# Batched cross-attention block with a ternary-weight, quantised feed-forward

A Trainium2 kernel in raw Bass, and a series of changes to it. Each change is traced through the code, then its result is given.

The 32 batches pass through a software pipeline of iterations -2 to 34, each of eight slots, and `JOBS` gives 27 matmul or transpose jobs per iteration with a slot and a batch offset. TensorE writes each job into one of three PSUM `work` banks in rotation; ScalarE or VectorE empties it, and the semaphores `full` and `evacuated`, with values from `uses_until`, tie the two sides together. For V, K and O jobs ScalarE writes an fp16 high part and raises `hi_done`, then VectorE writes the fp16 remainder. GpSimd does further splits and takes `ROUND` off the quantised activations, while the sync queue loads, stores and transposes probabilities through four buffers. VectorE orders its own instructions by a `dve.drain()` at every slot and some inside helpers; ScalarE drains once per iteration and otherwise relies on semaphores that return through other engines.

## The inputs

The reference program's inputs, by name, type and shape:

~~~text
x: float32 [32, 112, 256]
ctx_1024: float32 [32, 375, 256]
fside_Bx16_0: float32 [32, 16]
g_xattn: float32 [1]
g_ffn: float32 [1]
L0_xattn_ln1_w: float32 [256]
L0_xattn_ln1_b: float32 [256]
L0_xattn_ln2_w: float32 [256]
L0_xattn_ln2_b: float32 [256]
L0_xattn_Wq: float32 [256, 1024]
L0_xattn_Wkv: float32 [256, 2048]
L0_xattn_Wout: float32 [1024, 256]
L0_ffn_w1: float32 [1024, 256]
L0_ffn_b1: float32 [1024]
L0_ffn_w2: float32 [256, 1024]
L0_ffn_b2: float32 [256]
~~~

## The kernel

This version passes the check below.

~~~python
import concourse.bass as bass
from concourse import mybir
F32 = mybir.dt.float32
F16 = mybir.dt.float16
ALU = mybir.AluOpType
ACT = mybir.ActivationFunctionType
X = mybir.AxisListType.X
B, SQ, D = 32, 112, 256
SK, H, DH = 375, 16, 64
INNER = H * DH
FF = 1024
P = 128
KC = D // P
IC = INNER // P
TT, TP = 3, SK // 3
KEYS = [(0, P), (P, P), (2 * P, SK - 2 * P)]
PADK = 3 * P
HALF = 512
QPAD = 128
VW = DH + 1
EPS = 1e-5
W_SCALE = 64.0
ROUND = 1.5 * 2 ** 23
QMAX = 127.0
PAIRS = H // 2
SLOTS = PAIRS
LAG = 3
PBUF = 4
JOBS = [
    (0, "V01", 0), (0, "V02", 0), (0, "O0", -1),
    (1, "K0", 1), (1, "Q1", 0), (1, "K1", 1),
    (2, "XT", -2), (2, "V10", 0), (2, "K2", 1), (2, "ZX", 1),
    (3, "F0", -2), (3, "V11", 0), (3, "K3", 1), (3, "O1", -1),
    (4, "F1", -2), (4, "K4", 1), (4, "V12", 0), (4, "HT", -3),
    (5, "WO", -1), (5, "F2", -3),
    (6, "Q0", 1), (6, "K5", 1), (6, "Z0", 2),
    (7, "Z1", 2), (7, "K6", 1), (7, "K7", 1), (7, "V00", 1),
]
WORK_BANKS = 3
assert len(JOBS) % WORK_BANKS == 0
INDEX = {name: n for n, (_, name, _) in enumerate(JOBS)}
FIRST, LAST = -2, B + 2
def bank_of(name):
    return INDEX[name] % WORK_BANKS
def alive(batch):
    return 0 <= batch < B
def is_first(it, n):
    return it == n
def uses_until(it, name):
    j = INDEX[name]
    n = sum(alive(t + off) for t in range(FIRST, it) for m, (_, _, off) in enumerate(JOBS)
            if m % WORK_BANKS == j % WORK_BANKS)
    return n + sum(alive(it + JOBS[m][2]) for m in range(j % WORK_BANKS, j + 1, WORK_BANKS))
def iterations(body, between=None):
    for it in range(FIRST, LAST + 1):
        body(it, it % 2)
        if between and it < 4:
            between(it)
def build(nc, x, ctx, fside, g_x, g_f, ln1w, ln1b, ln2w, ln2b, wq, wkv, wout, w1, b1, w2, b2, out):
    from contextlib import ExitStack
    with ExitStack() as st:
        def sb(name, shape, dt=F32):
            return st.enter_context(nc.sbuf_tensor(name, shape, dt))
        def sem(name):
            return st.enter_context(nc.semaphore(name))
        stage = sb("stage", [P, 12 * INNER])
        wkv_f = stage[:, 0:4 * INNER].rearrange("p (k n) -> p k n", k=KC)
        wq_f = stage[:, 4 * INNER:6 * INNER].rearrange("p (k n) -> p k n", k=KC)
        wout_f = stage[:, 6 * INNER:8 * INNER].rearrange("p (k n) -> p k n", k=IC)
        w1_f = stage[:, 8 * INNER:10 * INNER].rearrange("p (k n) -> p k n", k=KC)
        w2_f = stage[:, 10 * INNER:12 * INNER].rearrange("p (k n) -> p k n", k=FF // P)
        x1_b2 = stage[0:SQ, 0:B * D]
        wkv_h, wkv_l = sb("wkv_h", [P, KC, 2 * INNER], F16), sb("wkv_l", [P, KC, 2 * INNER], F16)
        wq_h, wq_l = sb("wq_h", [P, KC, INNER], F16), sb("wq_l", [P, KC, INNER], F16)
        wout_h, wout_l = sb("wout_h", [P, IC, D], F16), sb("wout_l", [P, IC, D], F16)
        w1_t, w2_t = sb("w1_t", [P, KC, FF], F16), sb("w2_t", [P, FF // P, D], F16)
        ident, ident_h = sb("ident", [P, P]), sb("ident_h", [P, P], F16)
        ones, minus_half, round_col = sb("ones", [P, P]), sb("minus_half", [P, 4]), sb("round_col", [P, 1])
        lnw1, lnb1, lnw2, lnb2 = (sb(n, [P, KC]) for n in ("lnw1", "lnb1", "lnw2", "lnb2"))
        side, side_mul, side_add = (sb(n, [P, B, IC]) for n in ("side", "side_mul", "side_add"))
        gates, tanh_x, tanh_f = sb("gates", [P, 2]), sb("tanh_x", [P, 1]), sb("tanh_f", [P, 1])
        tanh_xs = sb("tanh_xs", [P, 1])
        b1_row, b2_row = sb("b1_row", [SQ, FF]), sb("b2_row", [SQ, D])
        w_abs, w_mean, w_inv = sb("w_abs", [P, 2]), sb("w_mean", [P, 2]), sb("w_inv", [P, 2])
        ctx_in, ctx_n = sb("ctx_in", [TP, TT, D]), sb("ctx_n", [TP, TT, D])
        x_in, x_n = sb("x_in", [SQ, D]), sb("x_n", [SQ, D])
        ctx_bn, ctx_mv, ctx_ve, ctx_rs = sb("ctx_bn", [TP, TT, 6]), sb("ctx_mv", [TP, TT, 2]), sb("ctx_ve", [TP, TT]), sb("ctx_rs", [TP, TT])
        ctx_nm, ctx_nb = sb("ctx_nm", [TP, TT]), sb("ctx_nb", [TP, TT])
        x_bn, x_mv, x_ve, x_rs = sb("x_bn", [SQ, 6]), sb("x_mv", [SQ, 2]), sb("x_ve", [SQ, 1]), sb("x_rs", [SQ, 1])
        x_nm, x_nb = sb("x_nm", [SQ, 1]), sb("x_nb", [SQ, 1])
        zf, zxf = sb("zf", [P, KC, SK]), sb("zxf", [P, KC, SQ])
        z = [sb(f"z{i}", [P, 2, KC, SK], F16) for i in range(2)]
        zx = sb("zx", [P, 2, KC, SQ], F16)
        k_h, k_l = sb("k_h", [P, IC, SK], F16), sb("k_l", [P, IC, SK], F16)
        v_h, v_l = sb("v_h", [P, TT, H, VW], F16), sb("v_l", [P, TT, H, VW], F16)
        q_f = sb("q_f", [P, IC, SQ])
        q_h, q_l = sb("q_h", [P, IC, SQ], F16), sb("q_l", [P, IC, SQ], F16)
        neg_max, row_inv = sb("neg_max", [SQ, 2]), sb("row_inv", [SQ, H])
        prob = sb("prob", [SQ, 2, 2, SK])
        pn = [sb(f"pn{i}", [SQ, 2, 2, PADK], F16) for i in range(PBUF)]
        pt = [sb(f"pt{i}", [P, 2, 2, TT, QPAD], F16) for i in range(PBUF)]
        attn = sb("attn", [SQ, INNER])
        ot_h, ot_l = sb("ot_h", [P, IC, SQ], F16), sb("ot_l", [P, IC, SQ], F16)
        x_res, x1 = sb("x_res", [SQ, D]), sb("x1", [SQ, D])
        x1_bn, x1_mv, x1_ve, x1_c = sb("x1_bn", [SQ, 6]), sb("x1_mv", [SQ, 2]), sb("x1_ve", [SQ, 1]), sb("x1_c", [SQ, 1])
        xc, xr, xq = sb("xc", [SQ, D]), sb("xr", [SQ, D]), sb("xq", [SQ, D], F16)
        amax1, clip1, inv1, qs1, deq1 = (sb(n, [SQ, 1]) for n in ("amax1", "clip1", "inv1", "qs1", "deq1"))
        xqt = sb("xqt", [P, KC, SQ], F16)
        hid, hid_g, hid_r = sb("hid", [SQ, FF]), sb("hid_g", [SQ, FF]), sb("hid_r", [SQ, FF])
        hid_q = sb("hid_q", [SQ, FF], F16)
        ssq, inv_ff, eps_col, g_ms, g_ve, g_rs = (sb(n, [SQ, 1]) for n in ("ssq", "inv_ff", "eps_col", "g_ms", "g_ve", "g_rs"))
        amax2, clip2, inv2, qs2, deq2, deq2t = (sb(n, [SQ, 1]) for n in ("amax2", "clip2", "inv2", "qs2", "deq2", "deq2t"))
        hqt = sb("hqt", [P, FF // P, SQ], F16)
        y = sb("y", [SQ, D])
        ps_s = st.enter_context(nc.psum_tensor("ps_s", [P, 2, HALF], F32))
        ps_o = st.enter_context(nc.psum_tensor("ps_o", [P, 2, HALF], F32))
        work = st.enter_context(nc.psum_tensor("work", [P, WORK_BANKS, HALF], F32))
        wk_in, wv_in, wq_in, wout_in, w1_in, w2_in, ln_in, small_in = (sem(n) for n in ("wk_in", "wv_in", "wq_in", "wout_in", "w1_in", "w2_in", "ln_in", "small_in"))
        ctx_loaded, x_loaded, res_loaded, y_stored = (sem(n) for n in ("ctx_loaded", "x_loaded", "res_loaded", "y_stored"))
        consts_ready, gates_ready, side_ready, abs_ready, abs_summed, mean_ready = (sem(n) for n in (
            "consts_ready", "gates_ready", "side_ready", "abs_ready", "abs_summed", "mean_ready"))
        hi_split, lo_split, tern_rounded, tern_ready = (sem(n) for n in ("hi_split", "lo_split", "tern_rounded", "tern_ready"))
        full = [sem(f"full{b}") for b in range(WORK_BANKS)]
        evacuated = [sem(f"evacuated{b}") for b in range(WORK_BANKS)]
        hi_done = sem("hi_done")
        ctx_stats, ctx_normed, z_ready = (sem(n) for n in ("ctx_stats", "ctx_normed", "z_ready"))
        zx_ready, quant2_ready, scaled2 = sem("zx_ready"), sem("quant2_ready"), sem("scaled2")
        x1_stats, x1_rms, x1_b2_ready, xq_ready, gelu_done, hid_sq, scaled, quant_ready, g_rms, hq_ready = (sem(n) for n in (
            "x1_stats", "x1_rms", "x1_b2_ready", "xq_ready", "gelu_done", "hid_sq", "scaled", "quant_ready", "g_rms", "hq_ready"))
        scored, max_ready, exp_done, p_hi, p_lo, pv_done = (sem(n) for n in (
            "scored", "max_ready", "exp_done", "p_hi", "p_lo", "pv_done"))
        turned = [sem(f"turned{i}") for i in range(PBUF)]
        o_normed, q_ready = sem("o_normed"), sem("q_ready")
        HI_JOBS = [n for _, n, _ in JOBS if n[0] in "VK" or n in ("O0", "O1")]
        def hi_until(it, name):
            off = {n: o for _, n, o in JOBS}
            n = sum(alive(t + off[m]) for t in range(FIRST, it) for m in HI_JOBS)
            return n + sum(alive(it + off[m]) for m in HI_JOBS[:HI_JOBS.index(name) + 1])
        block = st.enter_context(nc.Block())
        @block.sync
        def _(sp):
            def load_ctx(b):
                sp.dma_start(ctx_in[:], ctx[b].rearrange("(t p) d -> p t d", p=TP)).then_inc(ctx_loaded, 16)
            def load_x(b):
                sp.dma_start(x_in[:], x[b]).then_inc(x_loaded, 16)
            load_ctx(0)
            load_x(0)
            for dst, src in ((lnw1, ln1w), (lnb1, ln1b), (lnw2, ln2w), (lnb2, ln2b)):
                sp.dma_start(dst[:], src).then_inc(ln_in, 16)
            wkv_v = wkv.rearrange("(k p) n -> p k n", p=P)
            sp.dma_start(wkv_f[:, :, 0:INNER], wkv_v[:, :, 0:INNER]).then_inc(wk_in, 16)
            sp.dma_start(gates[:, 0:1], g_x.partition_broadcast(P)).then_inc(small_in, 16)
            sp.dma_start(gates[:, 1:2], g_f.partition_broadcast(P)).then_inc(small_in, 16)
            for r in range(2):
                sp.dma_start(side[DH * r:DH * (r + 1)].rearrange("p b c -> p (b c)"),
                             fside[r:r + 1, :].partition_broadcast(DH)).then_inc(small_in, 16)
            sp.dma_start(b1_row[:], b1.partition_broadcast(SQ)).then_inc(small_in, 16)
            sp.dma_start(b2_row[:], b2.partition_broadcast(SQ)).then_inc(small_in, 16)
            sp.dma_start(wq_f, wq.rearrange("(k p) n -> p k n", p=P)).then_inc(wq_in, 16)
            sp.dma_start(wkv_f[:, :, INNER:2 * INNER], wkv_v[:, :, INNER:2 * INNER]).then_inc(wv_in, 16)
            def setup(it):
                if it == -2:
                    sp.dma_start(wout_f, wout.rearrange("(k p) n -> p k n", p=P)).then_inc(wout_in, 16)
                    sp.dma_start(w1_f, w1.rearrange("(k p) n -> p k n", p=P)).then_inc(w1_in, 16)
                    sp.dma_start(w2_f, w2.rearrange("(k p) n -> p k n", p=P)).then_inc(w2_in, 16)
            def turn(b, p):
                g = b * PAIRS + p
                sp.wait_ge(p_lo, g + 1)
                if p >= PBUF or b > 0:
                    sp.wait_ge(pv_done, g + 1 - PBUF)
                sp.dma_start_transpose(pt[p % PBUF][:].rearrange("p a h t q -> p (a h t) q")[:, :, 0:SQ],
                                       pn[p % PBUF][:].rearrange("p a h k -> p (a h k)")).then_inc(turned[p % PBUF], 16)
            def body(it, par):
                for s in range(SLOTS):
                    if s == 0 and alive(it - 1):
                        turn(it - 1, PAIRS - 1)
                    if s > 0 and alive(it):
                        turn(it, s - 1)
                    if s == 0 and alive(it - 1):
                        if it > 1:
                            sp.wait_ge(x1_b2_ready, it - 1)
                        sp.dma_start(x_res[:], x[it - 1]).then_inc(res_loaded, 16)
                    if s == 6 and alive(it + 3):
                        sp.wait_ge(ctx_normed, it + 3)
                        load_ctx(it + 3)
                        load_x(it + 3)
                    if s == 7 and alive(it - 3):
                        sp.wait_ge(evacuated[bank_of("F2")], uses_until(it, "F2"))
                        sp.dma_start(out[it - 3], y[:]).then_inc(y_stored, 16)
            iterations(body, setup)
            sp.wait_ge(y_stored, 16 * B)
        @block.gpsimd
        def _(pool):
            g = nc.gpsimd
            g.memset(minus_half[:], -0.5)
            g.memset(ones[:], 1.0)
            g.memset(round_col[:], ROUND)
            g.memset(ident[:], 0.0)
            g.memset(ident_h[:], 0.0)
            pool.drain()
            for t in (ident, ident_h):
                g.affine_select(out=t[:], in_=t[:], compare_op=ALU.not_equal, fill=1.0, base=0,
                                pattern=[[-1, P]], channel_multiplier=1)
            g.memset(v_h[:, :, :, DH:VW], 1.0)
            g.memset(v_l[:, :, :, DH:VW], 0.0)
            for t in pt:
                g.memset(t[:], 0.0)
            for t in pn:
                i = g.memset(t[:], 0.0)
            i.then_inc(consts_ready, 1)
            pool.drain()
            def setup(it):
                if it != -2:
                    return
                pool.wait_ge(small_in, 16 * 6)
                f = DH ** -0.5
                g.tensor_scalar(side_mul[:], side[:], f / W_SCALE, f / W_SCALE, ALU.mult, ALU.add)
                g.tensor_scalar(side_add[:], side[:], f, 0.0, ALU.mult, ALU.add)
                pool.wait_ge(gates_ready, 1)
                g.tensor_scalar(tanh_xs[:], tanh_x[:], 1.0 / W_SCALE, 0.0, ALU.mult, ALU.add)
                g.tensor_scalar(b2_row[:], b2_row[:], tanh_f[0:SQ, :], 0.0, ALU.mult, ALU.add).then_inc(side_ready, 1)
            def split_p(b, p):
                pool.wait_ge(p_hi, b * PAIRS + p + 1)
                g.tensor_tensor(pn[p % PBUF][:, 1, :, 0:SK], prob[:, p % 2], pn[p % PBUF][:, 0, :, 0:SK],
                                ALU.subtract).then_inc(p_lo, 1)
            def split_q(it, name):
                bank, c = bank_of(name), slice(4 * int(name[1]), 4 * int(name[1]) + 4)
                pool.wait_ge(evacuated[bank], uses_until(it, name))
                g.tensor_copy(q_h[:, c, :], q_f[:, c, :])
                pool.drain()
                g.tensor_tensor(q_l[:, c, :], q_f[:, c, :], q_h[:, c, :], ALU.subtract).then_inc(q_ready, 1)
            def split_zx(it):
                pool.wait_ge(evacuated[bank_of("ZX")], uses_until(it, "ZX"))
                g.tensor_copy(zx[:, 0], zxf[:])
                pool.drain()
                g.tensor_tensor(zx[:, 1], zxf[:], zx[:, 0], ALU.subtract).then_inc(zx_ready, 1)
            def split_z(it, k, zb):
                pool.wait_ge(evacuated[bank_of(f"Z{k}")], uses_until(it, f"Z{k}"))
                g.tensor_copy(zb[:, 0, k], zf[:, k])
                pool.drain()
                g.tensor_tensor(zb[:, 1, k], zf[:, k], zb[:, 0, k], ALU.subtract).then_inc(z_ready, 1)
            def layernorm_apply(b):
                pool.wait_ge(ctx_stats, b + 1)
                g.tensor_tensor(ctx_rs[:], ctx_ve[:], minus_half[0:TP, 0:TT], ALU.pow)
                g.tensor_tensor(x_rs[:], x_ve[:], minus_half[0:SQ, 0:1], ALU.pow)
                pool.drain()
                g.tensor_tensor(ctx_nb[:], ctx_nm[:], ctx_rs[:], ALU.mult)
                g.tensor_tensor(x_nb[:], x_nm[:], x_rs[:], ALU.mult)
                pool.drain()
            def layernorm_write(b):
                for t in range(TT):
                    g.tensor_scalar(ctx_n[:, t, :], ctx_in[:, t, :], ctx_rs[:, t:t + 1], ctx_nb[:, t:t + 1], ALU.mult, ALU.add)
                g.tensor_scalar(x_n[:], x_in[:], x_rs[:], x_nb[:], ALU.mult, ALU.add).then_inc(ctx_normed, 1)
            def body(it, par):
                for s in range(SLOTS):
                    if s == 0 and alive(it - 1):
                        split_p(it - 1, PAIRS - 1)
                    if s > 0 and alive(it):
                        split_p(it, s - 1)
                    if s == 0 and alive(it + 1):
                        split_z(it - 1, 1, z[1 - par])
                    if s == 0 and alive(it - 3):
                        pool.wait_ge(hid_sq, it - 2)
                        g.tensor_scalar(g_ve[:], ssq[:], 1.0 / FF, EPS, ALU.mult, ALU.add)
                        pool.drain()
                        g.tensor_tensor(g_rs[:], g_ve[:], minus_half[0:SQ, 0:1], ALU.pow).then_inc(g_rms, 1)
                    if s == 1 and alive(it - 2):
                        pool.wait_ge(scaled, it - 1)
                        g.tensor_scalar(xq[:], xr[:], -ROUND, 1.0, ALU.add, ALU.mult).then_inc(xq_ready, 1)
                    if s == 1 and alive(it):
                        split_q(it, "Q1")
                    if s == 3 and alive(it + 1):
                        split_zx(it)
                    if s == 3 and alive(it - 3):
                        pool.wait_ge(scaled2, it - 2)
                        g.tensor_scalar(hid_q[:], hid_r[:], -ROUND, 1.0, ALU.add, ALU.mult).then_inc(hq_ready, 1)
                    if s == 4 and alive(it + 2):
                        layernorm_apply(it + 2)
                    if s == 5 and alive(it + 2):
                        layernorm_write(it + 2)
                    if s == 6 and alive(it - 1):
                        pool.wait_ge(x1_stats, it)
                        g.tensor_tensor(x1_c[:], x1_ve[:], minus_half[0:SQ, 0:1], ALU.pow).then_inc(x1_rms, 1)
                    if s == 6 and alive(it + 1):
                        split_q(it, "Q0")
                    if s == 7 and alive(it + 2):
                        split_z(it, 0, z[par])
                    if s == 7 and alive(it - 1):
                        g.tensor_tensor(x1_b2[:, bass.ds((it - 1) * D, D)], x1[:], b2_row[:], ALU.add).then_inc(x1_b2_ready, 1)
            iterations(body, setup)
        @block.scalar
        def _(act):
            a = nc.scalar
            def split_hi(loaded, w, hi_part):
                act.wait_ge(loaded, 16)
                a.activation(hi_part, w, ACT.Identity, scale=W_SCALE).then_inc(hi_split, 1)
            split_hi(wk_in, wkv_f[:, :, 0:INNER], wkv_h[:, :, 0:INNER])
            act.wait_ge(ln_in, 16 * 4)
            def setup(it):
                if it == -2:
                    split_hi(wq_in, wq_f, wq_h[:])
                    act.wait_ge(small_in, 16 * 6)
                    a.activation(tanh_x[:], gates[:, 0:1], ACT.Tanh)
                    a.activation(tanh_f[:], gates[:, 1:2], ACT.Tanh).then_inc(gates_ready, 1)
                    split_hi(wv_in, wkv_f[:, :, INNER:2 * INNER], wkv_h[:, :, INNER:2 * INNER])
            def hi(it, name, dst, src):
                b = bank_of(name)
                act.wait_ge(full[b], uses_until(it, name))
                a.activation(dst, src, ACT.Identity, scale=1.0 / W_SCALE if name[0] in "VK" else 1.0).then_inc(hi_done, 1)
            def job(it, name, b):
                bank = bank_of(name)
                if name[0] == "V":
                    half, t = int(name[1]), int(name[2])
                    r = slice(0, KEYS[t][1])
                    hi(it, name, v_h[r, t, half * 8:half * 8 + 8, 0:DH], work[r, bank, :].rearrange("p (h d) -> p h d", d=DH))
                if name[0] == "K":
                    hi(it, name, k_h[:, int(name[1]), :], work[:, bank, 0:SK])
                if name[0] == "O":
                    c = 4 * int(name[1])
                    hi(it, name, ot_h[:, c:c + 4, :], work[:, bank, 0:4 * SQ].rearrange("p (c q) -> p c q", c=4))
                if name[0] == "Q":
                    act.wait_ge(full[bank], uses_until(it, name))
                    for m in range(4):
                        c = 4 * int(name[1]) + m
                        mul, add = (t[:].rearrange("p b c -> p (b c)")[:, bass.ds(b * IC + c, 1)] for t in (side_mul, side_add))
                        i = a.activation(q_f[:, c, :], work[:, bank, m * SQ:(m + 1) * SQ], ACT.Identity, bias=add, scale=mul)
                    i.then_inc(evacuated[bank], 1)
                if name in ("Z0", "Z1"):
                    c = int(name[1])
                    act.wait_ge(full[bank], uses_until(it, name))
                    a.activation(zf[:, c, :], work[:, bank, 0:SK], ACT.Identity, bias=lnb1[:, c:c + 1],
                                 scale=lnw1[:, c:c + 1]).then_inc(evacuated[bank], 1)
                if name == "ZX":
                    act.wait_ge(full[bank], uses_until(it, name))
                    for c in range(KC):
                        i = a.activation(zxf[:, c, :], work[:, bank, c * SQ:(c + 1) * SQ], ACT.Identity, bias=lnb2[:, c:c + 1],
                                         scale=lnw2[:, c:c + 1])
                    i.then_inc(evacuated[bank], 1)
            def p_high(b, p):
                g = b * PAIRS + p
                act.wait_ge(exp_done, g + 1)
                if p >= PBUF or b > 0:
                    n = b * (PAIRS // PBUF) + p // PBUF
                    act.wait_ge(turned[p % PBUF], 16 * n)
                a.activation(pn[p % PBUF][:, 0, :, 0:SK], prob[:, p % 2], ACT.Identity).then_inc(p_hi, 1)
            def before_pair(it, s):
                if is_first(it, 0) and s == 3:
                    split_hi(wout_in, wout_f, wout_h[:])
                if is_first(it, 1) and s in (1, 2):
                    w = (w1_f, w2_f)[s - 1]
                    act.wait_ge(mean_ready, 1)
                    a.activation(w, w, ACT.Identity, bias=round_col[:], scale=w_inv[:, s - 1:s]).then_inc(tern_rounded, 1)
                if s == 0 and alive(it - 3):
                    a.activation(hid[:], hid_g[:], ACT.Square, accum_out=ssq[:]).then_inc(hid_sq, 1)
                if s == 1 and alive(it - 2):
                    act.wait_ge(quant_ready, it - 1)
                    a.activation(xr[:], xc[:], ACT.Identity, bias=round_col[0:SQ, :], scale=qs1[:]).then_inc(scaled, 1)
                if s == 3 and alive(it - 3):
                    act.wait_ge(quant2_ready, it - 2)
                    a.activation(hid_r[:], hid_g[:], ACT.Identity, bias=round_col[0:SQ, :],
                                 scale=qs2[:]).then_inc(scaled2, 1)
                if s == 5 and alive(it - 2):
                    act.wait_ge(evacuated[bank_of("F1")], uses_until(it, "F1"))
                    if alive(it - 3):
                        act.wait_ge(scaled2, it - 2)
                    a.activation(hid_g[:], hid[:], ACT.Gelu).then_inc(gelu_done, 1)
            def body(it, par):
                act.drain()
                for s in range(SLOTS):
                    before_pair(it, s)
                    if alive(it):
                        g = it * PAIRS + s
                        act.wait_ge(max_ready, g + 1)
                        if s >= 2 or it > 0:
                            act.wait_ge(p_lo, g - 1)
                        for h in range(2):
                            e = a.activation(prob[:, s % 2, h, :], ps_s[0:SQ, h, 0:SK], ACT.Exp, bias=neg_max[:, h:h + 1])
                        e.then_inc(exp_done, 1)
                    slot_jobs = [(name, off) for slot, name, off in JOBS if slot == s]
                    for n, (name, off) in enumerate(slot_jobs):
                        if alive(it + off):
                            job(it, name, it + off)
                        if n == 0 and alive(it):
                            p_high(it, s)
            iterations(body, setup)
        @block.vector
        def _(dve):
            v = nc.vector
            def split_lo(n, w, hi_part, lo_part):
                dve.wait_ge(hi_split, n)
                for k in range(w.shape[1]):
                    i = v.scalar_tensor_tensor(out=lo_part[:, k, :], in0=w[:, k, :], scalar=W_SCALE, in1=hi_part[:, k, :],
                                               op0=ALU.mult, op1=ALU.subtract)
                i.then_inc(lo_split, 1)
            def setup(it):
                if it == -2:
                    dve.wait_ge(side_ready, 1)
                if it == 0:
                    dve.wait_ge(abs_summed, 1)
                    v.tensor_scalar(w_mean[:], ps_o[:, 0, 4 * VW:4 * VW + 2], 1.0 / (FF * D), 1e-5, ALU.mult, ALU.max)
                    dve.drain()
                    v.reciprocal(w_inv[:], w_mean[:]).then_inc(mean_ready, 1)
            def prepare_weights(it, s):
                if is_first(it, -2) and s == 6:
                    split_lo(1, wkv_f[:, :, 0:INNER], wkv_h[:, :, 0:INNER], wkv_l[:, :, 0:INNER])
                if is_first(it, -1) and s == 1:
                    split_lo(2, wq_f, wq_h, wq_l)
                if is_first(it, -1) and s == 3:
                    split_lo(3, wkv_f[:, :, INNER:2 * INNER], wkv_h[:, :, INNER:2 * INNER], wkv_l[:, :, INNER:2 * INNER])
                if is_first(it, 0) and s in (2, 3):
                    dve.wait_ge((w1_in, w2_in)[s - 2], 16)
                    v.tensor_reduce(w_abs[:, s - 2:s - 1], (w1_f, w2_f)[s - 2].rearrange("p a b -> p (a b)"), X, ALU.add,
                                    apply_absolute_value=True).then_inc(abs_ready, 1)
                if is_first(it, 0) and s == 6:
                    split_lo(4, wout_f.rearrange("p (a k) n -> p a (k n)", a=2), wout_h[:].rearrange("p (a k) n -> p a (k n)", a=2),
                             wout_l[:].rearrange("p (a k) n -> p a (k n)", a=2))
                if is_first(it, 1) and s in (2, 4):
                    w = (w1_f, w2_f)[s // 2 - 1]
                    dve.wait_ge(tern_rounded, s // 2)
                    v.tensor_scalar(w, w, ROUND, 1.0, ALU.subtract, ALU.min)
                if is_first(it, 1) and s in (3, 6):
                    v.tensor_scalar((w1_t, w2_t)[s // 3 - 1][:], (w1_f, w2_f)[s // 3 - 1], -1.0, None,
                                    ALU.max).then_inc(tern_ready, 1)
            def evac_done(ins, name):
                ins.then_inc(evacuated[bank_of(name)], 1)
            def lo(it, name, dst, src, hi_part):
                dve.wait_ge(hi_done, hi_until(it, name))
                evac_done(v.scalar_tensor_tensor(out=dst, in0=src, scalar=1.0 / W_SCALE if name[0] in "VK" else 1.0,
                                                 in1=hi_part, op0=ALU.mult, op1=ALU.subtract), name)
            def heads(half):
                return ps_o[0:SQ, :, 0:4 * VW].rearrange("p b (h e) -> p b h e", e=VW)
            def invert_sums(b, half):
                n = H // 2
                dve.wait_ge(pv_done, b * PAIRS + 4 * (half + 1))
                v.reciprocal(row_inv[:, n * half:n * (half + 1)].rearrange("p (b h) -> p b h", b=2), heads(half)[:, :, :, DH])
            def normalise_heads(b, half):
                n = H // 2
                dve.drain()
                v.tensor_tensor(attn[:, half * HALF:(half + 1) * HALF].rearrange("p (b h d) -> p b h d", b=2, d=DH),
                                heads(half)[:, :, :, 0:DH],
                                row_inv[:, n * half:n * (half + 1)].rearrange("p (b h) -> p b h", b=2).unsqueeze(3).broadcast_to([SQ, 2, n // 2, DH]),
                                ALU.mult).then_inc(o_normed, 1)
            def job(it, name, b):
                bank = bank_of(name)
                if name[0] in "VKO":
                    if name[0] == "V":
                        half, t = int(name[1]), int(name[2])
                        r, c = slice(0, KEYS[t][1]), slice(half * 8, half * 8 + 8)
                        lo(it, name, v_l[r, t, c, 0:DH], work[r, bank, :].rearrange("p (h d) -> p h d", d=DH), v_h[r, t, c, 0:DH])
                    elif name[0] == "K":
                        c = int(name[1])
                        lo(it, name, k_l[:, c, :], work[:, bank, 0:SK], k_h[:, c, :])
                    else:
                        c = 4 * int(name[1])
                        lo(it, name, ot_l[:, c:c + 4, :], work[:, bank, 0:4 * SQ].rearrange("p (c q) -> p c q", c=4),
                           ot_h[:, c:c + 4, :])
                    return
                if name[0] in "QZ":
                    return
                if name == "WO":
                    dve.wait_ge(res_loaded, 16 * (b + 1))
                if name == "F2" and b > 0:
                    dve.wait_ge(y_stored, 16 * b)
                dve.wait_ge(full[bank], uses_until(it, name))
                if name == "WO":
                    i = v.scalar_tensor_tensor(out=x1[:], in0=work[0:SQ, bank, 0:D], scalar=tanh_xs[0:SQ, :], in1=x_res[:],
                                               op0=ALU.mult, op1=ALU.add)
                    evac_done(i, name)
                if name == "XT":
                    evac_done(v.tensor_scalar(xqt[:].rearrange("p c q -> p (c q)"),
                                              work[:, bank, :].bitcast(F16)[:, 0:KC * SQ], -QMAX - 1, QMAX, ALU.max, ALU.min), name)
                if name in ("F0", "F1"):
                    c = slice(int(name[1]) * HALF, (int(name[1]) + 1) * HALF)
                    i = v.scalar_tensor_tensor(out=hid[:, c], in0=work[0:SQ, bank, :], scalar=deq1[:], in1=b1_row[:, c],
                                               op0=ALU.mult, op1=ALU.add)
                    evac_done(i, name)
                if name == "HT":
                    evac_done(v.tensor_scalar(hqt[:].rearrange("p c q -> p (c q)"),
                                              work[:, bank, :].bitcast(F16)[:, 0:FF // P * SQ], -QMAX - 1, QMAX, ALU.max, ALU.min), name)
                if name == "F2":
                    dve.wait_ge(x1_b2_ready, b + 1)
                    evac_done(v.scalar_tensor_tensor(out=y[:], in0=work[0:SQ, bank, 0:D], scalar=deq2t[:], in1=x1_b2[:, bass.ds(b * D, D)],
                                                     op0=ALU.mult, op1=ALU.add), name)
            def bn_ctx(b, tiles):
                if tiles[0] == 0:
                    dve.wait_ge(ctx_loaded, 16 * (b + 1))
                for t in tiles:
                    v.bn_stats(ctx_bn[:, t, :], ctx_in[:, t, :])
            def bn_x(b):
                dve.wait_ge(x_loaded, 16 * (b + 1))
                v.bn_stats(x_bn[:], x_in[:])
            def layernorm_stats(b):
                for t in range(TT):
                    v.bn_aggr(ctx_mv[:, t, :], ctx_bn[:, t, :])
                v.bn_aggr(x_mv[:], x_bn[:])
                dve.drain()
                v.tensor_scalar(ctx_ve[:], ctx_mv[:, :, 1], EPS, None, ALU.add)
                v.tensor_scalar(ctx_nm[:], ctx_mv[:, :, 0], -1.0, None, ALU.mult)
                v.tensor_scalar(x_nm[:], x_mv[:, 0:1], -1.0, None, ALU.mult)
                v.tensor_scalar(x_ve[:], x_mv[:, 1:2], 1.0 + EPS, EPS * EPS, ALU.mult, ALU.add).then_inc(ctx_stats, 1)
            def x1_statistics(b):
                v.bn_stats(x1_bn[:], x1[:])
                dve.drain()
                v.bn_aggr(x1_mv[:], x1_bn[:])
                dve.drain()
                v.tensor_scalar(x1_ve[:], x1_mv[:, 1:2], 1.0 + EPS, EPS * EPS, ALU.mult, ALU.add).then_inc(x1_stats, 1)
                v.tensor_scalar(xc[:], x1[:], x1_mv[:, 0:1], None, ALU.subtract)
                dve.drain()
                v.tensor_reduce(amax1[:], xc[:], X, ALU.max, apply_absolute_value=True)
            def hidden_max(b):
                dve.wait_ge(gelu_done, b + 1)
                v.tensor_reduce(amax2[:], hid_g[:], X, ALU.max, apply_absolute_value=True)
            def scales(rms_ready, b, amax, rms, clip, inv, qs, deq, n):
                dve.wait_ge(rms_ready, b + 1)
                v.tensor_scalar(clip[:], amax[:], rms[:], 1e-5, ALU.mult, ALU.max)
                dve.drain()
                v.reciprocal(inv[:], clip[:])
                v.tensor_scalar(deq[:], clip[:], 1.0 / QMAX, w_mean[0:SQ, n:n + 1], ALU.mult, ALU.mult)
                dve.drain()
                if n:
                    v.tensor_scalar(deq2t[:], deq2[:], tanh_f[0:SQ, :], None, ALU.mult)
                i = v.scalar_tensor_tensor(out=qs[:], in0=inv[:], scalar=QMAX, in1=rms[:], op0=ALU.mult, op1=ALU.mult)
                i.then_inc(quant2_ready if n else quant_ready, 1)
            EARLY = (2, 3, 4)
            def before_jobs(it, s):
                prepare_weights(it, s)
                if s == 0 and alive(it + 2):
                    bn_ctx(it + 2, (0, 1))
                if s == 6 and alive(it - 1):
                    x1_statistics(it - 1)
            def after_first_job(it, s):
                if s == 2 and alive(it + 2):
                    bn_ctx(it + 2, (2,))
                    bn_x(it + 2)
                if s == 3 and alive(it + 2):
                    layernorm_stats(it + 2)
                if s == 7 and alive(it - 2):
                    hidden_max(it - 2)
            def after_jobs(it, s):
                if s == 1 and alive(it - 3):
                    scales(g_rms, it - 3, amax2, g_rs, clip2, inv2, qs2, deq2, 1)
                if s == 7 and alive(it - 1):
                    scales(x1_rms, it - 1, amax1, x1_c, clip1, inv1, qs1, deq1, 0)
            def body(it, par):
                for s in range(SLOTS):
                    dve.drain()
                    if alive(it):
                        dve.wait_ge(scored, it * PAIRS + s + 1)
                        v.tensor_reduce(neg_max[:], ps_s[0:SQ, :, 0:SK], X, ALU.max, negate=True).then_inc(max_ready, 1)
                    if s == 2 and alive(it - 1):
                        invert_sums(it - 1, 1)
                    if s == 6 and alive(it):
                        invert_sums(it, 0)
                    slot_jobs = [(name, off) for slot, name, off in JOBS if slot == s]
                    if s in EARLY:
                        name, off = slot_jobs.pop(0)
                        if alive(it + off):
                            job(it, name, it + off)
                    if s == 2 and alive(it - 1):
                        normalise_heads(it - 1, 1)
                    if s == 6 and alive(it):
                        normalise_heads(it, 0)
                    before_jobs(it, s)
                    if s in EARLY:
                        after_first_job(it, s)
                    for n, (name, off) in enumerate(slot_jobs):
                        if alive(it + off):
                            job(it, name, it + off)
                        if n == 0 and s not in EARLY:
                            after_first_job(it, s)
                    after_jobs(it, s)
            iterations(body, setup)
        @block.tensor
        def _(pe):
            t_ = nc.tensor
            def three(dst, pairs):
                for n, (sh, sl, mh, ml) in enumerate(pairs):
                    t_.matmul(dst, sh, mh, start=(n == 0), stop=False)
                    t_.matmul(dst, sh, ml, start=False, stop=False)
                    i = t_.matmul(dst, sl, mh, start=False, stop=(n == len(pairs) - 1))
                return i
            def results(it, names, but=None):
                last = {bank_of(n): n for n in sorted(names, key=INDEX.get)}
                for bank, n in last.items():
                    if bank != but:
                        pe.wait_ge(evacuated[bank], uses_until(it, n))
            def score(b, p):
                if p > 0 or b > 0:
                    pe.wait_ge(exp_done, b * PAIRS + p)
                results(b - 1, [f"K{p}"])
                if p % 4 == 0:
                    pe.wait_ge(q_ready, 2 * b + 1 + p // 4)
                rows = [slice(DH * h, DH * (h + 1)) for h in range(2)]
                for n, (q, k) in enumerate(((q_h, k_h), (q_h, k_l), (q_l, k_h))):
                    for h, r in enumerate(rows):
                        i = t_.matmul(ps_s[0:SQ, h, 0:SK], q[r, p, :], k[r, p, :], start=(n == 0), stop=(n == 2))
                i.then_inc(scored, 1)
            def apply(b, p):
                n = b * (PAIRS // PBUF) + p // PBUF + 1
                pe.wait_ge(turned[p % PBUF], 16 * n)
                if p % 4 == 0:
                    if p > 0 or b > 0:
                        pe.wait_ge(o_normed, 2 * b + p // 4)
                    if p == 0:
                        results(b - 1, ["V00"])
                        results(b, ["V01", "V02"])
                    else:
                        results(b, ["V10", "V11", "V12"])
                ptb = pt[p % PBUF]
                for h in range(2):
                    head = 2 * p + h
                    o = ps_o[:, head % 8 // 4, head % 4 * VW:(head % 4 + 1) * VW]
                    i = three(o, [(ptb[0:n_k, 0, h, t, :], ptb[0:n_k, 1, h, t, :], v_h[0:n_k, t, head, :], v_l[0:n_k, t, head, :])
                                  for t, (_, n_k) in enumerate(KEYS)])
                i.then_inc(pv_done, 1)
            def job(it, name, b, par):
                bank = bank_of(name)
                w = work[:, bank, :]
                wh = w.bitcast(F16)
                n = uses_until(it, name)
                if n > 1:
                    pe.wait_ge(evacuated[bank], n - 1)
                if name[0] == "K":
                    zb = z[1 - par]
                    if name == "K0":
                        pe.wait_ge(z_ready, 2 * b + 2)
                    c = slice(int(name[1]) * P, (int(name[1]) + 1) * P)
                    i = three(w[:, 0:SK], [(wkv_h[:, k, c], wkv_l[:, k, c], zb[:, 0, k, :], zb[:, 1, k, :]) for k in range(KC)])
                if name[0] == "V":
                    zb = z[1 - par] if name == "V00" else z[par]
                    half, t = int(name[1]), int(name[2])
                    c = slice(INNER + half * HALF, INNER + (half + 1) * HALF)
                    k0, n_k = KEYS[t]
                    r = slice(k0, k0 + n_k)
                    i = three(w[0:n_k, :], [(zb[:, 0, k, r], zb[:, 1, k, r], wkv_h[:, k, c], wkv_l[:, k, c]) for k in range(KC)])
                if name[0] == "Q":
                    pe.wait_ge(zx_ready, b + 1)
                    for m in range(4):
                        c0 = 4 * int(name[1]) + m
                        c = slice(c0 * P, (c0 + 1) * P)
                        i = three(w[:, m * SQ:(m + 1) * SQ],
                                  [(wq_h[:, k, c], wq_l[:, k, c], zx[:, 0, k, :], zx[:, 1, k, :]) for k in range(KC)])
                if name in ("Z0", "Z1"):
                    if name == "Z0":
                        pe.wait_ge(ctx_normed, b + 1)
                    c = int(name[1])
                    for t in range(TT):
                        i = t_.transpose(w[:, t * TP:(t + 1) * TP], ctx_n[:, t, c * P:(c + 1) * P], ident[0:TP, 0:TP])
                if name == "ZX":
                    for c in range(KC):
                        i = t_.transpose(w[:, c * SQ:(c + 1) * SQ], x_n[:, c * P:(c + 1) * P], ident[0:SQ, 0:SQ])
                if name in ("O0", "O1"):
                    pe.wait_ge(o_normed, 2 * b + 1 + int(name[1]))
                    for m in range(4):
                        c = 4 * int(name[1]) + m
                        i = t_.transpose(w[:, m * SQ:(m + 1) * SQ], attn[:, c * P:(c + 1) * P], ident[0:SQ, 0:SQ])
                if name == "WO":
                    results(it - 1, ["O0"], bank)
                    results(it, ["O1"], bank)
                    i = three(w[0:SQ, 0:D], [(ot_h[:, c, :], ot_l[:, c, :], wout_h[:, c, :], wout_l[:, c, :]) for c in range(IC)])
                if name == "XT":
                    pe.wait_ge(xq_ready, b + 1)
                    for c in range(KC):
                        i = t_.transpose(wh[:, c * SQ:(c + 1) * SQ], xq[:, c * P:(c + 1) * P], ident_h[0:SQ, 0:SQ])
                if name in ("F0", "F1"):
                    results(it, ["XT"], bank)
                    c = slice(int(name[1]) * HALF, (int(name[1]) + 1) * HALF)
                    for k in range(KC):
                        i = t_.matmul(w[0:SQ, :], xqt[:, k, :], w1_t[:, k, c], start=(k == 0), stop=(k == KC - 1))
                if name == "HT":
                    pe.wait_ge(hq_ready, b + 1)
                    for c in range(FF // P):
                        i = t_.transpose(wh[:, c * SQ:(c + 1) * SQ], hid_q[:, c * P:(c + 1) * P], ident_h[0:SQ, 0:SQ])
                if name == "F2":
                    results(it, ["HT"], bank)
                    for c in range(FF // P):
                        i = t_.matmul(w[0:SQ, 0:D], hqt[:, c, :], w2_t[:, c, :], start=(c == 0), stop=(c == FF // P - 1))
                i.then_inc(full[bank], 1)
            def setup(it):
                if it == -2:
                    pe.wait_ge(lo_split, 1)
                if it == 0:
                    pe.wait_ge(lo_split, 4)
                    pe.wait_ge(abs_ready, 2)
                    t_.matmul(ps_o[:, 0, 4 * VW:4 * VW + 2], ones[:], w_abs[:], start=True, stop=True).then_inc(abs_summed, 1)
                    pe.wait_ge(mean_ready, 1)
                if it == 1:
                    pe.wait_ge(tern_ready, 2)
            def body(it, par):
                for s in range(SLOTS):
                    if s < LAG and alive(it - 1):
                        apply(it - 1, PAIRS - LAG + s)
                    if s >= LAG and alive(it):
                        apply(it, s - LAG)
                    if alive(it):
                        score(it, s)
                    if is_first(it, -1) and s == 6:
                        pe.wait_ge(lo_split, 3)
                    for slot, name, off in JOBS:
                        if slot == s and alive(it + off):
                            job(it, name, it + off, par)
            pe.wait_ge(consts_ready, 1)
            iterations(body, setup)
def kernel(**inputs):
    import numpy as np
    import concourse.bacc as bacc
    from concourse.bass_utils import run_bass_kernel_spmd
    def cols(a):
        return np.ascontiguousarray(np.asarray(a).reshape(KC, P).T)
    i = {k: np.asarray(v) for k, v in inputs.items()}
    laid = {
        "x": i["x"], "ctx": i["ctx_1024"],
        "fside": i["fside_Bx16_0"].reshape(B, IC, 2).transpose(2, 0, 1).reshape(2, B * IC),
        "g_x": i["g_xattn"].reshape(1, 1), "g_f": i["g_ffn"].reshape(1, 1),
        "ln1w": cols(i["L0_xattn_ln1_w"]), "ln1b": cols(i["L0_xattn_ln1_b"]),
        "ln2w": cols(i["L0_xattn_ln2_w"]), "ln2b": cols(i["L0_xattn_ln2_b"]),
        "wq": i["L0_xattn_Wq"], "wkv": i["L0_xattn_Wkv"], "wout": i["L0_xattn_Wout"],
        "w1": i["L0_ffn_w1"].T, "b1": i["L0_ffn_b1"].reshape(1, FF),
        "w2": i["L0_ffn_w2"].T, "b2": i["L0_ffn_b2"].reshape(1, D),
    }
    nc = bacc.Bacc("TRN2", target_bir_lowering=False, num_devices=1)
    arrays, args = {}, []
    for name, a in laid.items():
        a = np.ascontiguousarray(a)
        arrays[f"in_{name}"] = a
        args.append(nc.dram_tensor(f"in_{name}", a.shape, mybir.dt.from_np(a.dtype), kind="ExternalInput").ap())
    args.append(nc.dram_tensor("out_0", (B, SQ, D), F32, kind="ExternalOutput").ap())
    build(nc, *args)
    r = run_bass_kernel_spmd(nc, [arrays], core_ids=[0])
    return r.results[0]["out_0"]
~~~

## The check

Each version is built for the chip and then run in the instruction-level simulator with its race detector on. The run must end, and the outputs must be finite and agree with the reference within bounds. A version can fail by a data race (a PSUM bank conflict among them), a semaphore race, a deadlock, NaN or inf, wrong values, a read of memory that it has not written, or a refusal by the build. The simulator fills memory that was never written with NaN and refuses most reads of bytes that still belong to an earlier tile.

## Change 1, to the kernel above

~~~diff
--- before.py
+++ after.py
@@ -42,6 +42,11 @@
 FIRST, LAST = -2, B + 2
 def bank_of(name):
     return INDEX[name] % WORK_BANKS
+def in_time(s):
+    return [(name, off) for slot, name, off in JOBS if slot == s][:-1]
+def held_over(it, s):
+    t, s = (it, s - 1) if s else (it - 1, SLOTS - 1)
+    return (t,) + [(name, off) for slot, name, off in JOBS if slot == s][-1]
 def alive(batch):
     return 0 <= batch < B
 def is_first(it, n):
@@ -367,6 +372,9 @@
             def body(it, par):
                 act.drain()
                 for s in range(SLOTS):
+                    t, name, off = held_over(it, s)
+                    if t >= FIRST and alive(t + off):
+                        job(t, name, t + off)
                     before_pair(it, s)
                     if alive(it):
                         g = it * PAIRS + s
@@ -376,8 +384,7 @@
                         for h in range(2):
                             e = a.activation(prob[:, s % 2, h, :], ps_s[0:SQ, h, 0:SK], ACT.Exp, bias=neg_max[:, h:h + 1])
                         e.then_inc(exp_done, 1)
-                    slot_jobs = [(name, off) for slot, name, off in JOBS if slot == s]
-                    for n, (name, off) in enumerate(slot_jobs):
+                    for n, (name, off) in enumerate(in_time(s)):
                         if alive(it + off):
                             job(it, name, it + off)
                         if n == 0 and alive(it):
@@ -543,7 +550,6 @@
                     scales(x1_rms, it - 1, amax1, x1_c, clip1, inv1, qs1, deq1, 0)
             def body(it, par):
                 for s in range(SLOTS):
-                    dve.drain()
                     if alive(it):
                         dve.wait_ge(scored, it * PAIRS + s + 1)
                         v.tensor_reduce(neg_max[:], ps_s[0:SQ, :, 0:SK], X, ALU.max, negate=True).then_inc(max_ready, 1)
@@ -551,7 +557,10 @@
                         invert_sums(it - 1, 1)
                     if s == 6 and alive(it):
                         invert_sums(it, 0)
-                    slot_jobs = [(name, off) for slot, name, off in JOBS if slot == s]
+                    t, name, off = held_over(it, s)
+                    if t >= FIRST and alive(t + off):
+                        job(t, name, t + off)
+                    slot_jobs = in_time(s)
                     if s in EARLY:
                         name, off = slot_jobs.pop(0)
                         if alive(it + off):
~~~

ScalarE and VectorE now run each slot's last job at the start of the next slot, through `in_time` and `held_over`, and VectorE loses its `dve.drain()` per slot. Two things are to be checked: whether `ctx_bn` and `x_bn` are complete when `layernorm_stats` reads them, and whether the `w1_f` values that `prepare_weights` writes in one slot are complete when it reads them in the next.

In iteration -2 no job of slots 0 to 3 is alive. VectorE issues `bn_ctx(it + 2, (0, 1))` in slot 0, `bn_ctx(it + 2, (2,))` and `bn_x(it + 2)` in slot 2, then `layernorm_stats(it + 2)` in slot 3. That is four `v.bn_stats` writes followed by `v.bn_aggr(ctx_mv[:, t, :], ctx_bn[:, t, :])`. The waits among them, on `ctx_loaded` and `x_loaded`, are raised by DMAs and say nothing of VectorE's own writes. The `dve.drain()` inside `layernorm_stats` comes after the `bn_aggr` calls, and the per-slot drain is gone. The first `bn_aggr` reads `ctx_bn[:, 0, :]` unordered: a data race.

The Trainium skill's VectorE page measured that one intervening instruction removes such a stale read. Three intervene here, so it is the check's ordering rule that is broken.

`w1_f` is a second fault: iteration 1 rewrites it in slot 2 and reads it in slot 3 with no drain between. Iteration -2 comes first.

Verdict: it fails with a data race.

Result: the version failed with a data race.

~~~text
RaceCondition: Single-core race (core 0)
READ(ctx_bn) without proper synchronization with prior op WRITE(ctx_bn) which is DVE instruction #1, but this READ is only synchronized with DVE instructions through #0.
Prior Instruction I-6609 : DVE BNStats wait:S[ctx_loaded]>=16 out=[dt.float32@ctx_bn_set:[[18, 125], [1, 6]]] in=[dt.float32@ctx_in_set:[[768, 125], [1, 256]]] 
Current Instruction I-6614 : DVE BNStatsAggregate out=[dt.float32@ctx_mv_set:[[6, 125], [1, 2]]] in=[dt.float32@ctx_bn_set:[[18, 125], [1, 6]]] 
~~~

## Change 2, to the kernel above

~~~diff
--- before.py
+++ after.py
@@ -42,6 +42,11 @@
 FIRST, LAST = -2, B + 2
 def bank_of(name):
     return INDEX[name] % WORK_BANKS
+def in_time(s):
+    return [(name, off) for slot, name, off in JOBS if slot == s][:-1]
+def held_over(it, s):
+    t, s = (it, s - 1) if s else (it - 1, SLOTS - 1)
+    return (t,) + [(name, off) for slot, name, off in JOBS if slot == s][-1]
 def alive(batch):
     return 0 <= batch < B
 def is_first(it, n):
@@ -367,6 +372,9 @@
             def body(it, par):
                 act.drain()
                 for s in range(SLOTS):
+                    t, name, off = held_over(it, s)
+                    if t >= FIRST and alive(t + off):
+                        job(t, name, t + off)
                     before_pair(it, s)
                     if alive(it):
                         g = it * PAIRS + s
@@ -533,6 +541,7 @@
                     bn_ctx(it + 2, (2,))
                     bn_x(it + 2)
                 if s == 3 and alive(it + 2):
+                    dve.drain()
                     layernorm_stats(it + 2)
                 if s == 7 and alive(it - 2):
                     hidden_max(it - 2)
@@ -551,7 +560,10 @@
                         invert_sums(it - 1, 1)
                     if s == 6 and alive(it):
                         invert_sums(it, 0)
-                    slot_jobs = [(name, off) for slot, name, off in JOBS if slot == s]
+                    t, name, off = held_over(it, s)
+                    if t >= FIRST and alive(t + off):
+                        job(t, name, t + off)
+                    slot_jobs = in_time(s)
                     if s in EARLY:
                         name, off = slot_jobs.pop(0)
                         if alive(it + off):
~~~

VectorE now runs each slot's last job in the next slot, ScalarE gains a `held_over` job call ahead of `before_pair`, and a `dve.drain()` precedes `layernorm_stats`. Two things are to be checked: whether `ctx_bn` and `x_bn` are complete when `layernorm_stats` reads them, and whether ScalarE runs each job exactly once, so that `hi_done` and `evacuated` match `hi_until` and `uses_until`.

VectorE keeps `dve.drain()` at the head of every slot. `bn_ctx` writes tiles 0 and 1 of `ctx_bn` in slot 0, and tile 2 and `x_bn` follow in slot 2. Slot 3 opens with a drain and has another directly before `layernorm_stats`. The Trainium skill's PSUM page says a drain waits until the engine is fully idle, so both buffers are complete.

ScalarE's loop after the Exp still takes `slot_jobs` with every job of the slot, while `held_over(it, s)` now runs the previous slot's last job as well. In iteration -2 the live jobs are `Z0`, last in slot 6, and `Z1` in slot 7. Slot 6 waits for `full[1]` >= 1 and writes `zf[:, 0, :]`. Slot 7 opens with `Z0` again: the same wait is already met, and it writes `zf[:, 0, :]` again. `act.drain()` stands only at the head of `body`, and no wait carries the first write's completion. The two writes race. `evacuated[1]` would also reach 2 for one use, but only when the second write completes.

Verdict: it fails with a data race.

Result: the version failed with a data race.

~~~text
RaceCondition: Single-core race (core 0)
WRITE(zf) without proper synchronization with prior op WRITE(zf) which is Activation instruction #2, but this WRITE is only synchronized with Activation instructions through #1.
Prior Instruction I-2949 : ACT Activation wait:S[full1]>=1 out=[dt.float32@zf_set:[[750, 128], [1, 375]]] in=[dt.float32@work_set+512:[[1536, 128], [1, 375]], dt.float32@lnb1_set:[[2, 128], [1, 1]], dt.float32@lnw1_set:[[2, 128], [1, 1]], 0] func=ActivationFunctionType.Identity  update:S[evacuated1]++1
Current Instruction I-2951 : ACT Activation wait:S[full1]>=1 out=[dt.float32@zf_set:[[750, 128], [1, 375]]] in=[dt.float32@work_set+512:[[1536, 128], [1, 375]], dt.float32@lnb1_set:[[2, 128], [1, 1]], dt.float32@lnw1_set:[[2, 128], [1, 1]], 0] func=ActivationFunctionType.Identity  update:S[evacuated1]++1
~~~

## Change 3, to the kernel above

This one passes the check and is taken as given; a later change starts from it.

~~~diff
--- before.py
+++ after.py
@@ -585,7 +585,7 @@
                     if bank != but:
                         pe.wait_ge(evacuated[bank], uses_until(it, n))
             def score(b, p):
-                if p > 0 or b > 0:
+                if p > 0 or not isinstance(b, int) or b > 0:
                     pe.wait_ge(exp_done, b * PAIRS + p)
                 results(b - 1, [f"K{p}"])
                 if p % 4 == 0:
@@ -599,7 +599,7 @@
                 n = b * (PAIRS // PBUF) + p // PBUF + 1
                 pe.wait_ge(turned[p % PBUF], 16 * n)
                 if p % 4 == 0:
-                    if p > 0 or b > 0:
+                    if p > 0 or not isinstance(b, int) or b > 0:
                         pe.wait_ge(o_normed, 2 * b + p // 4)
                     if p == 0:
                         results(b - 1, ["V00"])
~~~

## Change 4, on top of change 3

~~~diff
--- before.py
+++ after.py
@@ -38,24 +38,33 @@
 ]
 WORK_BANKS = 3
 assert len(JOBS) % WORK_BANKS == 0
+USES = len(JOBS) // WORK_BANKS
 INDEX = {name: n for n, (_, name, _) in enumerate(JOBS)}
 FIRST, LAST = -2, B + 2
+LOOP = (4, B - 4)
 def bank_of(name):
     return INDEX[name] % WORK_BANKS
 def alive(batch):
-    return 0 <= batch < B
+    return not isinstance(batch, int) or 0 <= batch < B
 def is_first(it, n):
-    return it == n
+    return isinstance(it, int) and it == n
 def uses_until(it, name):
+    if not isinstance(it, int):
+        return (it - LOOP[0]) * USES + uses_until(LOOP[0], name)
     j = INDEX[name]
     n = sum(alive(t + off) for t in range(FIRST, it) for m, (_, _, off) in enumerate(JOBS)
             if m % WORK_BANKS == j % WORK_BANKS)
     return n + sum(alive(it + JOBS[m][2]) for m in range(j % WORK_BANKS, j + 1, WORK_BANKS))
-def iterations(body, between=None):
-    for it in range(FIRST, LAST + 1):
+def iterations(eng, body, between=None):
+    for it in range(FIRST, LOOP[0]):
         body(it, it % 2)
-        if between and it < 4:
+        if between:
             between(it)
+    with eng.Fori(LOOP[0], LOOP[1], 2) as it:
+        body(it, 0)
+        body(it + 1, 1)
+    for it in range(LOOP[1], LAST + 1):
+        body(it, it % 2)
 def build(nc, x, ctx, fside, g_x, g_f, ln1w, ln1b, ln2w, ln2b, wq, wkv, wout, w1, b1, w2, b2, out):
     from contextlib import ExitStack
     with ExitStack() as st:
@@ -133,6 +142,8 @@
         o_normed, q_ready = sem("o_normed"), sem("q_ready")
         HI_JOBS = [n for _, n, _ in JOBS if n[0] in "VK" or n in ("O0", "O1")]
         def hi_until(it, name):
+            if not isinstance(it, int):
+                return (it - LOOP[0]) * len(HI_JOBS) + hi_until(LOOP[0], name)
             off = {n: o for _, n, o in JOBS}
             n = sum(alive(t + off[m]) for t in range(FIRST, it) for m in HI_JOBS)
             return n + sum(alive(it + off[m]) for m in HI_JOBS[:HI_JOBS.index(name) + 1])
@@ -166,7 +177,7 @@
             def turn(b, p):
                 g = b * PAIRS + p
                 sp.wait_ge(p_lo, g + 1)
-                if p >= PBUF or b > 0:
+                if p >= PBUF or not isinstance(b, int) or b > 0:
                     sp.wait_ge(pv_done, g + 1 - PBUF)
                 sp.dma_start_transpose(pt[p % PBUF][:].rearrange("p a h t q -> p (a h t) q")[:, :, 0:SQ],
                                        pn[p % PBUF][:].rearrange("p a h k -> p (a h k)")).then_inc(turned[p % PBUF], 16)
@@ -177,7 +188,7 @@
                     if s > 0 and alive(it):
                         turn(it, s - 1)
                     if s == 0 and alive(it - 1):
-                        if it > 1:
+                        if not isinstance(it, int) or it > 1:
                             sp.wait_ge(x1_b2_ready, it - 1)
                         sp.dma_start(x_res[:], x[it - 1]).then_inc(res_loaded, 16)
                     if s == 6 and alive(it + 3):
@@ -187,7 +198,7 @@
                     if s == 7 and alive(it - 3):
                         sp.wait_ge(evacuated[bank_of("F2")], uses_until(it, "F2"))
                         sp.dma_start(out[it - 3], y[:]).then_inc(y_stored, 16)
-            iterations(body, setup)
+            iterations(sp, body, setup)
             sp.wait_ge(y_stored, 16 * B)
         @block.gpsimd
         def _(pool):
@@ -287,7 +298,7 @@
                         split_z(it, 0, z[par])
                     if s == 7 and alive(it - 1):
                         g.tensor_tensor(x1_b2[:, bass.ds((it - 1) * D, D)], x1[:], b2_row[:], ALU.add).then_inc(x1_b2_ready, 1)
-            iterations(body, setup)
+            iterations(pool, body, setup)
         @block.scalar
         def _(act):
             a = nc.scalar
@@ -339,7 +350,7 @@
             def p_high(b, p):
                 g = b * PAIRS + p
                 act.wait_ge(exp_done, g + 1)
-                if p >= PBUF or b > 0:
+                if p >= PBUF or not isinstance(b, int) or b > 0:
                     n = b * (PAIRS // PBUF) + p // PBUF
                     act.wait_ge(turned[p % PBUF], 16 * n)
                 a.activation(pn[p % PBUF][:, 0, :, 0:SK], prob[:, p % 2], ACT.Identity).then_inc(p_hi, 1)
@@ -361,8 +372,6 @@
                                  scale=qs2[:]).then_inc(scaled2, 1)
                 if s == 5 and alive(it - 2):
                     act.wait_ge(evacuated[bank_of("F1")], uses_until(it, "F1"))
-                    if alive(it - 3):
-                        act.wait_ge(scaled2, it - 2)
                     a.activation(hid_g[:], hid[:], ACT.Gelu).then_inc(gelu_done, 1)
             def body(it, par):
                 act.drain()
@@ -371,7 +380,7 @@
                     if alive(it):
                         g = it * PAIRS + s
                         act.wait_ge(max_ready, g + 1)
-                        if s >= 2 or it > 0:
+                        if s >= 2 or not isinstance(it, int) or it > 0:
                             act.wait_ge(p_lo, g - 1)
                         for h in range(2):
                             e = a.activation(prob[:, s % 2, h, :], ps_s[0:SQ, h, 0:SK], ACT.Exp, bias=neg_max[:, h:h + 1])
@@ -382,7 +391,7 @@
                             job(it, name, it + off)
                         if n == 0 and alive(it):
                             p_high(it, s)
-            iterations(body, setup)
+            iterations(act, body, setup)
         @block.vector
         def _(dve):
             v = nc.vector
@@ -459,7 +468,7 @@
                     return
                 if name == "WO":
                     dve.wait_ge(res_loaded, 16 * (b + 1))
-                if name == "F2" and b > 0:
+                if name == "F2" and (not isinstance(b, int) or b > 0):
                     dve.wait_ge(y_stored, 16 * b)
                 dve.wait_ge(full[bank], uses_until(it, name))
                 if name == "WO":
@@ -569,7 +578,7 @@
                         if n == 0 and s not in EARLY:
                             after_first_job(it, s)
                     after_jobs(it, s)
-            iterations(body, setup)
+            iterations(dve, body, setup)
         @block.tensor
         def _(pe):
             t_ = nc.tensor
@@ -618,7 +627,7 @@
                 w = work[:, bank, :]
                 wh = w.bitcast(F16)
                 n = uses_until(it, name)
-                if n > 1:
+                if not isinstance(n, int) or n > 1:
                     pe.wait_ge(evacuated[bank], n - 1)
                 if name[0] == "K":
                     zb = z[1 - par]
@@ -700,7 +709,7 @@
                         if slot == s and alive(it + off):
                             job(it, name, it + off, par)
             pe.wait_ge(consts_ready, 1)
-            iterations(body, setup)
+            iterations(pe, body, setup)
 def kernel(**inputs):
     import numpy as np
     import concourse.bacc as bacc
~~~

Iterations 4 to `B - 5` become a device loop of two bodies per pass with register-valued `it`, and the `scaled2` wait before the Gelu goes. Two things are to be checked: whether `uses_until` and `hi_until` give the unrolled counts for every register value passed, `it - 1` included, and whether the Gelu's write of `hid_g` stays ordered after the read that fills `hid_r`.

Offsets run from -3 to 2, so every job is alive in iterations 3 to 29. Each bank then has `USES` = 9 jobs per iteration, and `HI_JOBS` has 16 entries. Register values run from 4 to 27, and `it - 1` reaches 3. There the formula gives nine less than `uses_until(4, name)`, exactly the nine uses separating the two. Both counts hold.

In slot 3 ScalarE reads `hid_g` into `hid_r` and raises `scaled2`; in slot 5 the Gelu overwrites `hid_g` after waiting only for `F1`. While `alive(it)` holds, slot 3's Exp follows the read, and `exp_done`, `scored` and `max_ready` bring its completion back in slot 4. In iteration 32 `O1`'s `hi_done` does so through VectorE's `F1`. In iteration 33 both are dead. The Gelu waits for `evacuated[2]` >= 286, which is `F1` of batch 31; `HT` of batch 30, which depends on `scaled2`, is use 287. The skill's ScalarE page says back-to-back ACTIVATEs overlap, so queue order completes nothing: the write of `hid_g` races with the read.

Verdict: it fails with a data race.

Result: the version failed with a data race.

~~~text
RaceCondition: Single-core race (core 0)
WRITE(hid_g) without proper synchronization with prior op READ(hid_g) which is Activation instruction #1797, but this WRITE is only synchronized with Activation instructions through #1796.
Prior Instruction I-2571 : ACT Activation wait:S[quant2_ready]>=31 out=[dt.float32@hid_r_set:[[1024, 112], [1, 1024]]] in=[dt.float32@hid_g_set:[[1024, 112], [1, 1024]], dt.float32@round_col_set:[[1, 112], [1, 1]], dt.float32@qs2_set:[[1, 112], [1, 1]], 0] func=ActivationFunctionType.Identity  update:S[scaled2]++1
Current Instruction I-2573 : ACT Activation wait:S[evacuated2]>=286 out=[dt.float32@hid_g_set:[[1024, 112], [1, 1024]]] in=[dt.float32@hid_set:[[1024, 112], [1, 1024]], 0, 1, 0] func=ActivationFunctionType.Gelu  update:S[gelu_done]++1
~~~

## Change 5, to the kernel above

This one passes the check and is taken as given; later changes start from it.

~~~diff
--- before.py
+++ after.py
@@ -42,6 +42,11 @@
 FIRST, LAST = -2, B + 2
 def bank_of(name):
     return INDEX[name] % WORK_BANKS
+def in_time(s):
+    return [(name, off) for slot, name, off in JOBS if slot == s][:-1]
+def held_over(it, s):
+    t, s = (it, s - 1) if s else (it - 1, SLOTS - 1)
+    return (t,) + [(name, off) for slot, name, off in JOBS if slot == s][-1]
 def alive(batch):
     return 0 <= batch < B
 def is_first(it, n):
~~~

## Change 6, on top of change 5

~~~diff
--- before.py
+++ after.py
@@ -372,6 +372,9 @@
             def body(it, par):
                 act.drain()
                 for s in range(SLOTS):
+                    t, name, off = held_over(it, s)
+                    if t >= FIRST and alive(t + off):
+                        job(t, name, t + off)
                     before_pair(it, s)
                     if alive(it):
                         g = it * PAIRS + s
@@ -381,8 +384,7 @@
                         for h in range(2):
                             e = a.activation(prob[:, s % 2, h, :], ps_s[0:SQ, h, 0:SK], ACT.Exp, bias=neg_max[:, h:h + 1])
                         e.then_inc(exp_done, 1)
-                    slot_jobs = [(name, off) for slot, name, off in JOBS if slot == s]
-                    for n, (name, off) in enumerate(slot_jobs):
+                    for n, (name, off) in enumerate(in_time(s)):
                         if alive(it + off):
                             job(it, name, it + off)
                         if n == 0 and alive(it):
@@ -556,7 +558,10 @@
                         invert_sums(it - 1, 1)
                     if s == 6 and alive(it):
                         invert_sums(it, 0)
-                    slot_jobs = [(name, off) for slot, name, off in JOBS if slot == s]
+                    t, name, off = held_over(it, s)
+                    if t >= FIRST and alive(t + off):
+                        job(t, name, t + off)
+                    slot_jobs = in_time(s)
                     if s in EARLY:
                         name, off = slot_jobs.pop(0)
                         if alive(it + off):
~~~

ScalarE and VectorE now run each slot's last job at the start of the next slot, with `dve.drain()` kept at every slot. Two things are to be checked: whether every wait on `evacuated` or `hi_done` for a held-over job can be met without a cycle among the engines, and whether each job still runs once and in the order that `uses_until` and `hi_until` count.

On VectorE a held-over job follows slot s's `scored` wait and any `invert_sums`. TensorE posts its `full` in slot s - 1 and issues `apply` and `score(it, s)` before any job of slot s. ScalarE opens slot s with its half, which needs only `full`. So when `K2` waits for `K1`'s bank, or `Z0` for `F2`'s, all that the held-over job needs from TensorE is already issued. `F2`'s `y_stored` and `x1_b2_ready` come from earlier iterations. `apply(it, 0)` needs `V00`, evacuated in slot 0, but runs in slot 3. No cycle forms.

`in_time(s)` drops one entry, and `held_over` returns that entry with its own `t`, so `uses_until` and `hi_until` get the original iteration and the sequence remains that of `JOBS`. Every slot has at least two jobs, so `slot_jobs.pop(0)` and `p_high` still run. `t >= FIRST` skips the call before iteration -2, and slot 7 of iteration 34 has no live job. Each job runs once. VectorE's half of a held-over job writes nothing that VectorE reads, so the per-slot drains still order VectorE's reads of its own writes.

Verdict: it passes the check.

Result: the version passed the check.
